# A change to a kernel

A Trainium2 kernel in Tile. Each change is traced through the code before it is run; then its result is given, and at the end why.

## The inputs

From the reference program:

~~~python
kernel_name = 'mk_decoder_postln_d4_seqx_r8_2b7f1e'
~~~

The reference program's inputs, by name, type and shape:

~~~text
x: float32 [8, 56, 256]
ctx_512: float32 [8, 1500, 64]
L0_attn_Wq: float32 [256, 2048]
L0_attn_Wk: float32 [256, 1024]
L0_attn_Wv: float32 [256, 1024]
L0_attn_Wg: float32 [256, 8]
L0_attn_Wc: float32 [2048, 256]
L0_attn_bc: float32 [256]
L0_xattn_Wq: float32 [2048, 256]
L0_xattn_w_kc_q: float32 [16, 128, 192]
L0_xattn_w_kc_kv: float32 [16, 128, 64]
L0_xattn_W_qr: float32 [16, 192, 64]
L0_xattn_W_kr: float32 [16, 64, 64]
L0_xattn_Wo: float32 [256, 2048]
L0_ffn_w_router: float32 [256, 128]
L0_ffn_w_gate: float32 [256, 1024]
L0_ffn_w_up: float32 [256, 1024]
L0_ffn_w_down: float32 [128, 256]
L0_ffn_amplitudes: float32 [128, 8, 2]
L0_ffn_expert_scale: float32 [128]
L0_ffn_shared_w_gate: float32 [256, 256]
L0_ffn_shared_w_up: float32 [256, 256]
L0_ffn_shared_w_down: float32 [256, 256]
L1_attn_q_weight: float32 [256, 256]
L1_attn_k_weight: float32 [256, 256]
L1_attn_v_weight: float32 [256, 256]
L1_attn_o_weight: float32 [256, 256]
L1_attn_q_bias: float32 [256]
L1_attn_k_bias: float32 [256]
L1_attn_v_bias: float32 [256]
L1_attn_o_bias: float32 [256]
L1_xattn_Wq: float32 [256, 256]
L1_xattn_Wkv_expand: float32 [512, 64]
L1_xattn_Wout: float32 [256, 256]
L1_ffn_router_w: float32 [16, 256]
L1_ffn_router_bias: float32 [16]
L1_ffn_Wu: float32 [16, 256, 128]
L1_ffn_Wg: float32 [16, 256, 128]
L1_ffn_Wd: float32 [16, 128, 256]
L1_ffn_Su: float32 [1, 256, 256]
L1_ffn_Sg: float32 [1, 256, 256]
L1_ffn_Sd: float32 [1, 256, 256]
L2_attn_q_w: float32 [256, 256]
L2_attn_kv_w: float32 [128, 256]
L2_attn_c_w: float32 [256, 256]
L2_xattn_Wq: float32 [2048, 256]
L2_xattn_w_kc_q: float32 [16, 128, 192]
L2_xattn_w_kc_kv: float32 [16, 128, 64]
L2_xattn_W_qr: float32 [16, 192, 64]
L2_xattn_W_kr: float32 [16, 64, 64]
L2_xattn_Wo: float32 [256, 2048]
L2_ffn_gate_w: float32 [8, 256]
L2_ffn_w_gate: float32 [8, 128, 256]
L2_ffn_w_up: float32 [8, 128, 256]
L2_ffn_w_down: float32 [8, 256, 128]
L2_ffn_sh_gate: float32 [256, 256]
L2_ffn_sh_up: float32 [256, 256]
L2_ffn_sh_down: float32 [256, 256]
L2_ffn_se_gate_w: float32 [1, 256]
L3_attn_norm_w: float32 [256]
L3_attn_wq: float32 [2048, 256]
L3_attn_wk: float32 [2048, 256]
L3_attn_wv: float32 [2048, 256]
L3_attn_wo: float32 [256, 2048]
L3_attn_qA: float32 [16, 256]
L3_attn_qB: float32 [2048, 16]
L3_attn_kA: float32 [16, 256]
L3_attn_kB: float32 [2048, 16]
L3_attn_vA: float32 [16, 256]
L3_attn_vB: float32 [2048, 16]
L3_attn_oA: float32 [16, 2048]
L3_attn_oB: float32 [256, 16]
L3_xattn_Wq: float32 [2048, 256]
L3_xattn_w_kc_q: float32 [16, 128, 192]
L3_xattn_w_kc_kv: float32 [16, 128, 64]
L3_xattn_W_qr: float32 [16, 192, 64]
L3_xattn_W_kr: float32 [16, 64, 64]
L3_xattn_Wo: float32 [256, 2048]
L3_ffn_router_w: float32 [8, 256]
L3_ffn_wg: float32 [8, 256, 176]
L3_ffn_wu: float32 [8, 256, 176]
L3_ffn_wd: float32 [8, 176, 256]
L3_ffn_sg: float32 [256, 352]
L3_ffn_su: float32 [256, 352]
L3_ffn_sd: float32 [352, 256]
~~~

## The kernel

This version passes the check below. Parts that the changes do not touch are left out, as marked.

~~~python
from contextlib import ExitStack, contextmanager, nullcontext
import numpy as np
import concourse.bass as bass
import concourse.tile as tile
from concourse import bass_isa, mybir
from concourse._compat import with_exitstack
F32 = mybir.dt.float32
BF16 = mybir.dt.bfloat16
U32 = mybir.dt.uint32
AF = mybir.ActivationFunctionType
ALU = mybir.AluOpType
AX = mybir.AxisListType
PSUM = bass.MemoryType.PSUM
NB, S, D = 8, 56, 256
T = NB * S
TT = 112
NT = T // TT
L, DC = 1500, 64
HL = L // 2
KB, NKB = 32, 47
KP = 24
# ... lines 22 to 35 left out
def _consts():
# ... lines 37 to 56 left out
    def tables(n, dim):
        inv = (f(1.0) / f(10000.0) ** (np.arange(0, dim, 2, dtype=f) / f(dim))).astype(f)
        ang = (np.arange(n, dtype=f)[:, None] * inv[None, :]).astype(f)
        return np.sin(ang).astype(f), np.cos(ang).astype(f)
# ... lines 61 to 66 left out
    parts["r2_sin"] = sin[:, pair].T * np.where(p % 2 == 0, -1.0, 1.0).astype(f)[:, None]
    half = 64
    theta = (f(1.0) / f(10000.0) ** (np.arange(half, dtype=f) / f(half))).astype(f)
    ang = (np.arange(S, dtype=f)[:, None] * theta[None, :]).astype(f)
    ang = np.concatenate([ang, ang], axis=-1)
    parts["r3_cos"] = np.cos(ang).astype(f).T
    parts["r3_sin"] = np.sin(ang).astype(f).T * np.where(p < half, -1.0, 1.0).astype(f)[:, None]
    cols, at = [], 0
# ... lines 75 to 80 left out
    sin, cos = (np.repeat(a, 2, axis=-1) for a in tables(L, DC))
    sin = sin * np.where(np.arange(DC) < DC // 2, -1.0, 1.0).astype(f)
    cos, sin = (np.tile(_blocks(a[None]), (4, 1)).reshape(128, 3, 1, -1) for a in (cos, sin))
    rope = np.concatenate([cos, sin], axis=2).reshape(128, -1)
    return np.concatenate(cols, axis=1).astype(f), rope.astype(f)
CONSTS, KV_ROPE = _consts()
def _spread(dk):
    i = np.arange(128) % 32
    head = i if dk == 8 else np.where(i < 16, i % 8 // 4 * 8 + i // 8 * 4 + i % 4, -1)
    return (head[:, None] == np.arange(D)[None, :] // dk).astype(np.float32)
# ... lines 91 to 93 left out
def _beside(*arrays):
    out = []
    for a in arrays:
        a = np.asarray(a)
        a = a.reshape(a.shape[0], -1)
        if a.shape[0] < 128:
            a = np.concatenate([a, np.zeros((128 - a.shape[0], a.shape[1]), a.dtype)])
        out.append(a)
    return np.ascontiguousarray(np.concatenate(out, axis=1))
# ... lines 103 to 105 left out
def _pack(i):
# ... lines 107 to 115 left out
    w["l0a_t"] = _beside(_rows(i[p + "Wg"]), np.broadcast_to(i[p + "bc"], (128, D)))
# ... lines 117 to 129 left out
        w[f"l{n}x_v"] = i[p + "w_kc_kv"].transpose(1, 0, 2).reshape(128, -1)
    p = "L0_ffn_"
    w["l0f_g"] = _groups(i[p + "w_gate"], 512)
    w["l0f_u"] = _groups(i[p + "w_up"], 512)
    w["l0f_1"] = _beside(_rows(i[p + "w_router"]), i[p + "w_down"], _rows(i[p + "shared_w_gate"]))
    w["l0f_2"] = _beside(_rows(i[p + "shared_w_up"]), _rows(i[p + "shared_w_down"]))
    w["l0f_t"] = _beside(i[p + "amplitudes"], i[p + "expert_scale"][:, None])
    p = "L1_attn_"
    names = [p + n + "_weight" for n in "qkvo"]
# ... lines 139 to 145 stand in the diff
    w["l1x_2"] = _beside(kv[:D].T, kv[D:].T, ctx[:, :S].transpose(2, 0, 1).reshape(DC, T))
    w["l1x_t"] = _spread(16)
    p = "L1_ffn_"
    for n, k in (("g", "Wu"), ("u", "Wg")):
        w[f"l1f_{n}"] = _groups(i[p + k].transpose(1, 0, 2).reshape(D, -1), 512)
    w["l1f_d"] = i[p + "Wd"].transpose(1, 0, 2).reshape(128, -1)
    w["l1f_1"] = _beside(_rows(i[p + "Su"][0]), _rows(i[p + "Sg"][0]))
    w["l1f_2"] = _beside(
# ... lines 154 to 160 left out
    w["l2a_1"] = _beside(*[_rows(a.T) for a in (q, swapped(q), k, swapped(k))])
    w["l2a_2"] = _beside(_rows(kv[64:].T), _rows(i[p + "c_w"].T), _spread(16))
# ... lines 163 to 166 left out
    w["l2f_1"] = _beside(_rows(i[p + "sh_gate"].T), _rows(i[p + "sh_up"].T))
    w["l2f_2"] = _beside(
# ... lines 169 to 173 left out
    w["l3a_o"] = _rows(i[p + "wo"].T)
    def lows(parts):
        low = np.zeros((4, 32, 3 * D), np.float32)
        for at, (narrow, wide, n) in zip(low, parts):
# ... lines 178 to 185 left out
    for n, k in (("g", "wg"), ("u", "wu")):
        own = i[p + k].transpose(1, 0, 2).reshape(D, -1)
        w[f"l3f_{n}"] = _groups(np.concatenate([own, i[p + "s" + n], np.zeros((D, 288), own.dtype)], axis=1), 512)
    down = np.concatenate([i[p + "wd"].reshape(-1, D), i[p + "sd"], np.zeros((32, D), np.float32)])
    w["l3f_d"] = _rows(down)
    w["l3f_e"] = (np.arange(96)[:, None] % 32 == np.arange(11 * 128)[None, :] // 176).astype(np.float32)
# ... lines 192 to 201 left out
class Decoder:
    def __init__(self, ctx, tc, ins, out):
        self.tc, self.nc, self.ins, self.out = tc, tc.nc, ins, out
        pool = lambda name, bufs, **k: ctx.enter_context(tc.tile_pool(name=name, bufs=bufs, **k))
# ... lines 206 to 210 left out
        nc.scalar.dma_start(self.C, ins["consts"])
        self.X = self.cpool.tile([TT, NT, D], F32, name="X")
        nc.sync.dma_start(self.X, ins["x"])
        self.xT = self.cpool.tile([128, 2, T], F32, name="xT")
        dram = pool("dram", 1, space=bass.MemoryType.DRAM)
        self.kv = dram.tile([NB * KB, KP * 2 * DC], F32, name="kv")
        self.kvT = dram.tile([NB, 128, KP * KB], F32, name="kvT")
        self.loaded = {}
        self.ident = self.const("ident")
        self.ones = self.const("ones")
        self.idb = self.cpool.tile([128, 128], BF16, name="idb")
        nc.vector.tensor_copy(self.idb, self.ident)
# ... lines 223 to 228 left out
    def const(self, name):
        at, rows, cols = CONST_COLS[name]
        return self.C[:rows, at : at + cols]
# ... lines 232 to 239 left out
    def bank2(self, name):
        return self.ps2.tile([128, 2, 512], F32, tag="ps2", name=name)
    def bank(self, name):
        if self.ps1 is None:
            return self.bank2(name)[:, 0, :]
        return self.ps1.tile([128, 512], F32, tag="ps1", name=name)
# ... lines 246 to 262 left out
    def fields(self, name, *cols):
        (t,), at, out = self.parts(name), 0, []
        for c in cols:
            out.append(t[:, at : at + c])
            at += c
        assert at == t.shape[1], (name, at, t.shape)
        return out
    def heads(self, name, n=128):
        parts = [t.rearrange("p (c m) -> p c m", c=2) for t in self.parts(name)]
        per = parts[0].shape[2] // n
# ... lines 273 to 275 left out
    def rowsets(self, name, n):
        parts = self.parts(name)
        per = parts[0].shape[1] // n
        return lambda j: parts[j // per][:, j % per * n : (j % per + 1) * n]
    def mm(self, out, terms, fixed=False):
        for n, (lhsT, rhs) in enumerate(terms):
            ins = self.nc.tensor.matmul(out, lhsT, rhs, start=n == 0, stop=n == len(terms) - 1)
            if fixed:
                self.tc.keep_in_program_order(ins)
    def ordered(self, call, *args, **kw):
        now = self.nc.cur_bb.bb.instructions
        old = len(now)
        call(*args, **kw)
        now = self.nc.cur_bb.bb.instructions
        assert len(now) > old
        for i in range(old, len(now)):
            before = next((x for x in reversed(now[:i]) if x.engine == now[i].engine), None)
            if before is not None:
                self.tc.add_manual_dep(
                    now[i], before.name, mybir.DependencyInfo(mybir.DependencyClass.NoSync, mybir.DependencyReason.DATA),
                    reason="order",
                )
# ... lines 298 to 304 left out
    def tok(self, t):
        return slice(t * TT, (t + 1) * TT)
    def transpose_x(self, src, dst, scale=None):
# ... lines 308 to 326 left out
    def finish(self, terms_of, twice=False, last=False, early=True, turn=True):
        mv = self.moments()
        for t in range(NT):
            self.add(mv, t, terms_of(t), twice)
            if early and t == NT - 2:
                self.norm(mv, range(NT - 1), last)
        groups = (range(NT - 1), range(NT - 1, NT)) if early else (range(NT),)
        self.norm(mv, groups[-1], last)
        if turn and not last:
            for tiles in groups:
                self.turn_x(tiles)
    def moments(self):
        return self.small.tile([TT, NT, 2], F32, tag="mv", name="mv")
    def add(self, mv, t, terms, twice=False):
        nc, X = self.nc, self.X
        ps = self.bank("ps_y")
# ... lines 343 to 350 left out
    def norm(self, mv, tiles, last=False):
        nc, X, of = self.nc, self.X, slice(tiles[0], tiles[-1] + 1)
# ... lines 353 to 357 left out
    def turn_x(self, tiles, ps=None):
        nc, of = self.nc, slice(tiles[0] * TT, (tiles[-1] + 1) * TT)
# ... lines 360 to 365 left out
    def expanded(self, pool, n):
        sel = pool.tile([n, n, 128], F32, name="sel")
        self.nc.vector.tensor_copy(sel, self.ident[:n, :n].unsqueeze(2).to_broadcast([n, n, 128]))
        return sel
    def expanded3(self, pool, n):
        sel = pool.tile([96, n, 128], BF16, bufs=1, name="sel3")
        self.nc.gpsimd.tensor_copy(sel, self.const("thirds")[:96, :n].unsqueeze(2).to_broadcast([96, n, 128]))
        return sel
    def context(self, pool):
# ... lines 375 to 386 left out
        def rotate(step):
            raw, turn = shaped(loaded[step]), shaped(pool.tile([128, n], F32, bufs=1, name="turn"))
# ... lines 389 to 395 left out
        def store(step):
            third, half = divmod(step, 2)
            own = loaded.pop(step)
            nc.gpsimd.dma_start(self.kv[half * 128 : (half + 1) * 128, third * n : (third + 1) * n], own)
            ps = self.bank2("ps_kvT")
            for j in range(KP // 3):
                ins = nc.tensor.transpose(ps[:, j // 4, j % 4 * 128 : (j % 4 + 1) * 128], own[:, j * 128 : (j + 1) * 128], self.ident)
# ... lines 403 to 415 left out
    def l0_attn(self):
        nc, tc, ident = self.nc, self.tc, self.ident
        wq, wk, wv = (self.heads(f"l0a_{n}") for n in "qkv")
# ... lines 419 to 421 left out
        xT = self.xT
        with tc.tile_pool(name="l0a", bufs=2) as pool, tc.tile_pool(name="ctx", bufs=2) as cpool:
            rotate, store = self.context(cpool)
            yT = pool.tile([128, 16, T], F32, bufs=1, name="yT")
            sel = self.expanded(pool, 8)
# ... lines 427 to 438 left out
            R = 64 + S
            def own(u):
                return slice(0, 64) if u == 0 else slice(64, R)
# ... lines 442 to 448 left out
            made, scored = {}, {}
            nc.gpsimd.tensor_tensor(self.X, self.X, bc[:TT].unsqueeze(1).to_broadcast([TT, NT, D]), ALU.add)
            def products(h):
# ... lines 452 to 456 left out
                kps = self.bank("ps_k")
# ... lines 458 to 481 left out
            def gather(h):
# ... lines 483 to 487 left out
                rec = pool.tile([128, 2, T], F32, name="rec")
# ... lines 489 to 547 left out
    def xattn(self, n):
        nc, tc = self.nc, self.tc
        qrT, krT = self.rowsets(f"l{n}x_r", 192), self.rowsets(f"l{n}x_k", DC)
        kckv, wo = self.rowsets(f"l{n}x_v", DC), self.rowsets(f"l{n}x_o", D)
        with tc.tile_pool(name="xa", bufs=1) as outer:
# ... lines 553 to 565 left out
        for half in range(2):
# ... lines 567 to 591 left out
        for odd, call in enumerate((self.nc.scalar.copy, self.nc.vector.tensor_copy)):
# ... lines 593 to 599 left out
        for odd in range(2):
# ... lines 601 to 608 left out
        xT = self.xT
        kcq = [a.rearrange("p (j k) -> p j k", j=8) for a in self.parts(f"l{n}x_c")]
        wq = [a.rearrange("p (j k m) -> p j k m", j=2, k=2) for a in self.parts(f"l{n}x_q")]
# ... lines 612 to 642 left out
        xT, nc = self.xT, self.nc
        wq, kcq = self.heads(f"l{n}x_q"), self.rowsets(f"l{n}x_c", 192)
# ... lines 645 to 648 left out
        def projected(h):
            ps = self.bank("ps_qh")
            self.mm(ps[:, :T], [(wq(c, h), xT[:, c, :]) for c in range(2)], fixed=True)
            qh = heads[h] = pool.tile([128, T], F32, name="qh")
            nc.scalar.copy(qh, ps[:, :T])
# ... lines 654 to 660 left out
            turn = pool.tile([96, 2, T], F32, name="turn")
# ... lines 662 to 691 left out
    def x_tiles(self, pool, P, qa, wm, kckv, wo, kvs, kvTs, rows_of, columns):
        nc = self.nc
        QL = HL // 2
        NI, NJ, CELL, do = 7, 6, 8 * KB, self.ordered
        mv = self.moments()
        sums, es, diags = {}, {}, {}
        sc4, acc = P[:, 0:4], P[:, 4:8]
# ... lines 699 to 702 left out
        num, other, rec = (pool.tile([128, 512], F32, name=name) for name in ("num", "other", "rec"))
# ... lines 704 to 719 left out
                    sums[b] = pool.tile([128, 8], F32, bufs=3, name="sums")
# ... lines 721 to 739 left out
        def gather(b, j, to=acc):
# ... lines 741 to 762 left out
        def kept(quarter):
            to = wm[:, 2 * quarter : 2 * quarter + 2, :].rearrange("p j (c n) -> p (j c) n", c=2)
# ... lines 765 to 773 left out
        def spread(b):
# ... lines 775 to 786 left out
        def spread_out(rec=rec):
            do(nc.scalar.copy, by_query(rec), by_quarter(acc[:, :, 256:384]))
        def half_of(to, odd, swap, of=acc, quarters=slice(0, 4)):
            mine, its = (slice(DC * o, DC * (o + 1)) for o in (odd, odd ^ swap))
# ... lines 791 to 794 left out
        def place(b, engine, odd, num=num, rec=rec):
# ... lines 796 to 886 left out
        for quarters in (slice(0, 2), slice(2, 4)):
            for odd in range(2):
                half_of(twin, odd, 1, sc4, quarters)
            for odd in range(2):
                mine = slice(DC * odd, DC * (odd + 1))
                a, c = (by_query(x[mine])[:, quarters] for x in (last, twin))
                do(nc.vector.tensor_tensor, a, c, by_quarter(sc4[mine, quarters, 96 * odd : 96 * odd + 128]), ALU.add)
        for odd in range(2):
            place(b, nc.vector, odd, last, inv)
        self.turn_x(range(t), acc[:, 0:2])
        x, ps = self.X[:, t, :], sc4[:TT, 0, 256:512]
# ... lines 898 to 903 left out
    def router(self, pool, w, n, k, eps=0.0, bias=None, best_of_scores=False):
        nc, xT, ident = self.nc, self.xT, self.ident
        small = lambda name, *shape: pool.tile([TT, *shape], F32, bufs=1, name=name)
        ps = self.bank("ps_lg")
# ... lines 908 to 951 left out
        ps = self.bank("ps_comb")
# ... lines 953 to 959 left out
        ps = self.bank2("ps_glu")
# ... lines 961 to 971 left out
    def l0_ffn(self):
# ... lines 973 to 976 left out
        amp, scale = self.fields("l0f_t", 16, 1)
        wr, sg, su, sd = (a.rearrange("p (c n) -> p c n", c=2) for a in (wr, sg, su, sd))
        with tc.tile_pool(name="l0f", bufs=2) as pool:
# ... lines 980 to 1004 left out
    def l1_ffn(self):
# ... lines 1006 to 1009 left out
        sd, wr, bias = self.fields("l1f_2", 512, 32, 16)
        wr, sg, su, sd = (a.rearrange("p (c n) -> p c n", c=2) for a in (wr, sg, su, sd))
        with tc.tile_pool(name="l1f", bufs=2) as pool:
            comb = self.router(pool, wr, 16, 2, bias=bias)
            sel = self.expanded3(pool, 16)
# ... lines 1015 to 1018 left out
            for e in range(16):
                self.glu(pool, h[:, e, :], lambda c: gate(c, e), lambda c: up(c, e), (sel[:, e, :], comb))
            self.finish(
                lambda t: [(h[:, 16 + j, self.tok(t)], sd[:, j, :]) for j in range(2)]
                + [(h[:, e, self.tok(t)], wd(e)) for e in range(16)]
            )
    def l2_ffn(self):
# ... lines 1026 to 1028 left out
        sg, su = self.fields("l2f_1", 512, 512)
        sd, wr, se = self.fields("l2f_2", 512, 16, 256)
        sg, su, sd, wr, se = (a.rearrange("p (c n) -> p c n", c=2) for a in (sg, su, sd, wr, se))
        with tc.tile_pool(name="l2f", bufs=2) as pool:
            comb = self.router(pool, wr, 8, 2)
            sel = self.expanded3(pool, 8)
            ps = self.bank("ps_se")
            self.mm(ps[:, :T], [(se[:, c, :], self.xT[:, c, :]) for c in range(2)])
# ... lines 1037 to 1039 left out
            for j in range(2):
                at = slice(j * 128, (j + 1) * 128)
                self.glu(pool, h[:, 8 + j, :], lambda c: sg[:, c, at], lambda c: su[:, c, at])
                nc.gpsimd.tensor_tensor(h[:, 8 + j, :], h[:, 8 + j, :], sig, ALU.mult)
            for e in range(8):
                self.glu(pool, h[:, e, :], lambda c: gate(c, e), lambda c: up(c, e), (sel[:, e, :], comb))
            self.finish(
                lambda t: [(h[:, 8 + j, self.tok(t)], sd[:, j, :]) for j in range(2)]
                + [(h[:, e, self.tok(t)], wd(e)) for e in range(8)],
                turn=False,
            )
    def l3_ffn(self):
# ... lines 1052 to 1054 left out
        (wr,) = self.fields("l3f_t", 16)
        wr = wr.rearrange("p (c n) -> p c n", c=2)
        with tc.tile_pool(name="l3f", bufs=2) as pool:
# ... lines 1058 to 1061 left out
            sel = lambda j: wide[:, j * 128 : (j + 1) * 128]
# ... lines 1063 to 1065 left out
            for j in (11, 12, 13, *range(11)):
                cut = lambda f: lambda c: f(c, j)[:, : rows(j)]
                self.glu(pool, h[: rows(j), j, :], cut(gate), cut(up), (sel(j), comb) if j < 11 else None)
            self.finish(
                lambda t: [(h[: rows(j), j, self.tok(t)], wd(j)[: rows(j)]) for j in (11, 12, 13, *range(11))], last=True
            )
    def softmax8(self, pool, ps, scale, sums):
# ... lines 1073 to 1078 left out
        nc.vector.tensor_tensor(e4, view, mx.unsqueeze(3).to_broadcast([TT, 2, 4, TT]), ALU.subtract)
        nc.scalar.activation(e, e, AF.Exp, scale=scale)
        nc.vector.tensor_reduce(sums, e, AX.X, ALU.add)
        return e
    def transposed8(self, pool, e):
        nc = self.nc
        ps = self.bank2("ps_pT")
        for j in range(8):
            nc.tensor.transpose(ps[:TT, j // 4, (j % 4) * TT : (j % 4 + 1) * TT], e[:, j, :], self.ident[:TT, :TT])
        eT = pool.tile([TT, 8, TT], F32, name="probT")
        nc.scalar.copy(eT.rearrange("p (u j) k -> p u (j k)", u=2), ps[:TT, :, :T])
        return eT
    def head_values(self, pool, terms, dk, groups=16):
        nc = self.nc
# ... lines 1093 to 1140 stand in the diff
        for e in E:
            nc.gpsimd.memset(e[:, :, S:], 0.0)
        sums = pool.tile([128, NT, 32], F32, bufs=1, name="sums")
# ... lines 1144 to 1150 stand in the diff
        def pe(*args, **kw):
            tc.keep_in_program_order(nc.tensor.matmul(*args, **kw))
        def scores(n):
            t, unit = units[n]
            ps = self.bank2("ps_s")
            if causal:
                for r in range(2):
                    pe(ps[:, r, :T], idb, later, start=True, stop=False)
            for c, at in ((unit, slice(0, T)),) if dk == 8 else ((0, slice(0, T // 2)), (1, slice(T // 2, T))):
                for r in range(2):
                    rows = slice(64 * r, 64 * r + 64)
                    for u in range(2):
                        pe(
                            ps[64 * u : 64 * u + 64, r, at], q[rows, c, 2 * t + u, :],
                            KX[rows, c, 2 * t + u].rearrange("p j s -> p (j s)"), start=not causal, stop=not causal or at.stop == T,
# ... lines 1166 to 1171 left out
            nc.vector.tensor_tensor(e4, view, mx.unsqueeze(3).to_broadcast([128, 2, 8, S]), ALU.subtract)
            nc.scalar.activation(e[:, :, :S], e[:, :, :S], AF.Exp, scale=scale)
            nc.vector.tensor_reduce(sums[:, t, 16 * unit : 16 * unit + 16], e[:, :, :S], AX.X, ALU.add)
        ets = {}
        def turned(n):
            e = E[n % 3].rearrange("p (j i) k -> p j (i k)", i=2)
            eT = ets[n] = pool.tile([128, 8, 2, S], F32, name="eT")
            for r in range(2):
                ps = self.bank("ps_eT")
                for j in range(4):
                    tc.keep_in_program_order(nc.tensor.transpose(ps[:, j * 128 : (j + 1) * 128], e[:, 4 * r + j, :], ident))
                of = ps.rearrange("p (j q) -> p j q", q=64)[:, :, :S]
                nc.scalar.copy(eT[:, 4 * r : 4 * r + 4].rearrange("p j u q -> p (j u) q"), of)
        def outputs(n):
            t, unit = units[n]
            eT = ets.pop(n)
            for u in range(2):
                b = 2 * t + u
                for j in range(8):
                    r = j // 4
                    if dk == 8:
                        c, group, of, first, last = unit, 2 * r + j % 4 // 2, 8 * unit + j, j % 2 == 0, j % 2 == 1
                    else:
                        c, group, first, last = j % 4 // 2, 2 * r + j % 2, True, True
                        of = 4 * c + group
                    pe(
# ... lines 1198 to 1223 stand in the diff
        r = pool.tile(list(s.shape), F32, bufs=1, name="r" + name)
        nc.vector.reciprocal(r, s)
        nc.vector.tensor_tensor(out, x, r.unsqueeze(2).to_broadcast(list(x.shape)), ALU.mult)
        nc.vector.tensor_scalar(out, out, ROUND, ROUND, ALU.add, ALU.subtract)
        nc.vector.tensor_scalar(out, out, 7.0, -8.0, ALU.min, ALU.max)
        nc.vector.tensor_tensor(out, out, s.unsqueeze(2).to_broadcast(list(x.shape)), ALU.mult)
    def decompose(self, pool, src, res):
        nc, ident = self.nc, self.ident
        G = T // 32
        tile_ = lambda name, *n: pool.tile([128, *n], F32, bufs=1, name=name)
        x = src.rearrange("p c (g k) -> p (c g) k", k=32)
        y = res.rearrange("p c (g k) -> p (c g) k", k=32)
        lo, mid, cmax = tile_("lo", 2 * G), tile_("mid", 2 * G), tile_("cmax", 2 * G)
        top_ = tile_("hi", 2 * G)
        nc.vector.tensor_reduce(top_, x, AX.X, ALU.max)
        nc.vector.tensor_reduce(lo, x, AX.X, ALU.min)
        nc.vector.tensor_tensor(mid, top_, lo, ALU.add)
        nc.vector.tensor_scalar_mul(mid, mid, 0.5)
        nc.vector.tensor_tensor(cmax, top_, mid, ALU.subtract)
        nc.vector.tensor_tensor(lo, mid, lo, ALU.subtract)
        nc.vector.tensor_tensor(cmax, cmax, lo, ALU.max)
        t1, top = tile_("t1", G), pool.tile([G, 1], F32, bufs=1, name="top")
        nc.vector.tensor_tensor(t1, cmax[:, :G], cmax[:, G:], ALU.max)
        ps = self.bank("ps_top")
        nc.tensor.transpose(ps[:G, :128], t1, ident)
        nc.vector.tensor_tensor(y, x, mid.unsqueeze(2).to_broadcast([128, 2 * G, 32]), ALU.subtract)
        nc.vector.tensor_reduce(top, ps[:G, :128], AX.X, ALU.max)
        ps = self.bank("ps_tmax")
        nc.tensor.transpose(ps[:, :G], top.to_broadcast([G, 128]), ident[:G, :G])
        tmax = tile_("tmax", 2, G)
        nc.vector.tensor_copy(tmax, ps[:, :G].unsqueeze(1).to_broadcast([128, 2, G]))
        tmax = tmax.rearrange("p c g -> p (c g)")
        f, over = tile_("f", 2 * G), tile_("over", 2 * G, 7)
        steps = self.const("doubling").unsqueeze(1).to_broadcast([128, 2 * G, 7])
        nc.vector.tensor_tensor(over, tmax.unsqueeze(2).to_broadcast([128, 2 * G, 7]), steps, ALU.mult)
        nc.vector.tensor_tensor(over, over, cmax.unsqueeze(2).to_broadcast([128, 2 * G, 7]), ALU.is_lt)
        nc.vector.tensor_tensor(over, over, steps, ALU.mult)
        nc.vector.tensor_reduce(f, over, AX.X, ALU.add)
        nc.vector.tensor_scalar_add(f, f, 2.0**-7)
        nc.vector.tensor_tensor(f, f, tmax, ALU.mult)
        nc.vector.tensor_scalar(f, f, 1.0 / 7.0, 1e-9, ALU.mult, ALU.max)
        self.qdq(pool, y, y, f, "x")
        return mid
    def l1_attn(self):
        nc, tc, ident = self.nc, self.tc, self.ident
        G = T // 32
        nat = [a.rearrange("p (a n) -> p a n", a=4) for a in self.parts("l1a_n")]
        wT_ = [a.rearrange("p (m c n) -> p m c n", m=2, c=2) for a in self.parts("l1a_w")]
# ... lines 1272 to 1277 stand in the diff
                s = wp.tile([128, 8], F32, name="ws")
                dq = wp.tile([128, 8, D], F32, name="dq")
                for k in range(2):
                    nc.vector.tensor_reduce(s[:, 4 * k : 4 * k + 4], nat[k], AX.X, ALU.max, apply_absolute_value=True)
                    self.behind(self.mark)
                nc.vector.tensor_scalar(s, s, 1.0 / 7.0, 1e-9, ALU.mult, ALU.max)
                for k in range(2):
                    self.qdq(wp, dq[:, 4 * k : 4 * k + 4, :], nat[k], s[:, 4 * k : 4 * k + 4], f"w{k}")
                for m in range(4):
                    ps = self.bank2("ps_dT")
                    for c in range(2):
                        for o in range(2):
                            nc.tensor.transpose(
                                ps[:, c, o * 128 : (o + 1) * 128], dq[:, 2 * m + o, c * 128 : (c + 1) * 128], ident
# ... lines 1292 to 1364 stand in the diff
        w4 = [a for two in w4 for a in two]
        wv, wo, spread = self.fields("l2a_2", 128, 512, D)
        wv, wo = (a.rearrange("p (c n) -> p c n", c=2) for a in (wv, wo))
        tab = [self.const(n).unsqueeze(1).to_broadcast([128, NB, S]) for n in ("r2_cos", "r2_sin")]
        with tc.tile_pool(name="l2a", bufs=2) as pool:
            view = lambda a: a.rearrange("p (b s) -> p b s", b=NB)
            q, k = self.head_queries(pool), pool.tile([128, 2, T], F32, bufs=1, name="k")
            for m in (1, 0):
                for o in range(2):
                    d = [pool.tile([128, T], F32, name=f"d{j}") for j in range(2)]
                    ps = self.bank2("ps_qk2")
                    for j in range(2):
                        at = slice(o * 128, (o + 1) * 128)
                        self.mm(ps[:, j, :T], [(w4[2 * m + j][:, c, at], xT[:, c, :]) for c in range(2)])
# ... lines 1379 to 1390 stand in the diff
        low = [(a[:, : 2 * D], a[:, 2 * D :]) for a in self.parts("l3a_l") + self.parts("l3a_lo")]
        (nw,) = self.fields("l3a_t", 2)
        R = 64 + S
        def own(u):
            return slice(0, 64) if u == 0 else slice(64, R)
        def cols(b):
            return slice(b * S, b * S + (64 if b % 2 == 0 else S))
        def pe(*args, **kw):
            tc.keep_in_program_order(nc.tensor.matmul(*args, **kw))
        def summed(out, terms):
            for n, (lhsT, rhs) in enumerate(terms):
                pe(out, lhsT, rhs, start=n == 0, stop=n == len(terms) - 1)
        def merged(group, half, two, double=True):
            wide, narrow = low[group]
            parts = (2 * two, 2 * two + 1)
            if double:
                ps = self.bank2("ps_low")
                banks = [ps[:, n, :] for n in range(2)]
            else:
                banks = [self.bank("ps_low1") for _ in range(2)]
            for j in range(2 if group == 3 else 1):
                for part, bank in zip(parts, banks):
                    rows = slice(32 * part, 32 * part + 16)
                    if group == 3:
                        at = slice(j * D, (j + 1) * D)
                        terms = [(wide[rows, (2 * half + j) * 128 : (2 * half + j + 1) * 128], narrow[rows])]
                    else:
                        at = slice(0, 512)
                        terms = [(narrow[rows, half * 128 : (half + 1) * 128], wide[rows])]
                    self.mm(bank[:, at], terms, fixed=True)
            def added():
                for part, bank in zip(parts, banks):
                    k, n = ("o", part) if group == 3 else LOWS[group][part]
                    to = w[k][n][:, half * 512 : (half + 1) * 512]
                    self.ordered(nc.vector.scalar_tensor_tensor, to, bank, 1.0 / 16.0, to, ALU.mult, ALU.add)
# ... lines 1426 to 1428 left out
        with tc.tile_pool(name="l3a", bufs=2) as pool:
            yT = pool.tile([128, 16, T], F32, bufs=1, name="yT")
            hT = pool.tile([128, 2, T], F32, bufs=1, name="hT")
            V = pool.tile([128, NB, 8, 128], F32, bufs=1, name="V")
            E = [pool.tile([128, NT, 2, 64], F32, bufs=1, name=f"E{n}") for n in range(2)]
# ... lines 1434 to 1436 left out
            with tc.tile_pool(name="l3n", bufs=1) as np_:
# ... lines 1438 to 1448 left out
                self.transpose_x(hx, hT, scale=nw)
            cos4 = self.const("r3_cos").unsqueeze(1).unsqueeze(1).to_broadcast([128, 2, NB, S])
            sin = self.const("r3_sin").unsqueeze(1).to_broadcast([128, 2 * NB, S])
            qks, soft, ets = {}, {}, {}
            def products(h, later=False):
                ps = self.bank2("ps_qk3")
                for j, k in enumerate("qk"):
                    summed(ps[:, j, :T], [(head(k, c, h), hT[:, c, :]) for c in range(2)])
                sw = pool.tile([128, 2, T], F32, name="sw")
                nc.scalar.copy(sw[:64], ps[64:, :, :T])
                nc.scalar.copy(sw[64:], ps[:64, :, :T])
                qk = qks[h] = pool.tile([128, 2, T], F32, bufs=4, name="qk3")
                def rotated():
                    view = lambda a: a.rearrange("p j (b s) -> p j b s", b=NB)
                    flat = sw.rearrange("p j (b s) -> p (j b) s", b=NB)
                    for args in ((view(qk), view(ps[:, :, :T]), cos4), (flat, flat, sin)):
                        if later:
                            self.ordered(nc.vector.tensor_tensor, *args, ALU.mult)
                        else:
                            nc.vector.tensor_tensor(*args, ALU.mult)
# ... lines 1469 to 1472 left out
            def values(b):
                ps = self.bank2("ps_v3")
                for part in range(4):
                    wv = w["v"][part].rearrange("p (c x y n) -> p c x y n", c=2, x=2, y=2)
                    for i in range(2):
                        rows, at = (own(0), cols(b)) if i == 0 and b % 2 == 0 else (slice(64 * i, 64 * i + S), slice(b * S, b * S + S))
                        summed(ps[rows, part // 2, part % 2 * D : (part % 2 + 1) * D], [(hT[:, c, at], wv[:, c, :, i, :]) for c in range(2)])
                to = V[:, b].rearrange("p (z x) n -> p z (x n)", z=2)
                if b % 2 == 0:
                    nc.scalar.copy(to[:R], ps[:R])
                else:
                    nc.scalar.copy(to[:S], ps[:S])
                    nc.vector.tensor_copy(to[64:R], ps[64:R])
            def scores(n):
# ... lines 1487 to 1498 left out
                mx, sums = pool.tile([128, 8], F32, name="mx3"), pool.tile([128, 8], F32, name="sums3")
# ... lines 1500 to 1506 left out
            def turned(n):
                ps = self.bank("ps_eT")
                for t in range(NT):
                    of = E[n % 2][:R, t].rearrange("p i k -> p (i k)")
                    tc.keep_in_program_order(nc.tensor.transpose(ps[:, t * 128 : t * 128 + R], of, ident[:R, :R]))
                eT = ets[n] = pool.tile([128, NT, 2, S], F32, name="eT3")
                of = ps.rearrange("p (t u q) -> p (t u) q", u=2, q=64)[:, :, :S]
# ... lines 1514 to 1549 left out
            wo = lambda h: w["o"][h // 4][:, h % 4 * D : (h % 4 + 1) * D]
# ... lines 1551 to 1582 left out
def kernel(**inputs):
# ... lines 1584 to 1587 left out
    ins = {k: nc.dram_tensor(f"in_{k}", a.shape, mybir.dt.from_np(a.dtype), kind="ExternalInput").ap() for k, a in arrays.items()}
# ... lines 1589 to 1593 left out
~~~

## The check

Each version is built for the chip and then run in the instruction-level simulator with its race detector on. The run must end, and the outputs must be finite and agree with the reference within bounds. A version can fail by a data race, a semaphore race, a deadlock, NaN or inf, wrong values, a read of memory that it has not written, or a refusal by the build. The simulator fills memory that was never written with NaN and refuses most reads of bytes that still belong to an earlier tile. Tile gives a tile its slot at its first write; tiles of one tag take their slots in the order in which the code first writes them, while other ready work may be reordered; a deadlock over slots is found when the kernel is built.

## Change 1, to the kernel above

~~~diff
--- before.py
+++ after.py
@@ -139,7 +139,7 @@
     w["l1a_n"] = _beside(*[_rows(i[n]) for n in names])
     w["l1a_w"] = _beside(*[_rows(i[n].T) for n in names])
     w["l1a_b"] = np.concatenate([i[p + n + "_bias"] for n in "qkvo"])[None, :]
-    w["l1a_s"] = _beside(_spread(8), (np.arange(T)[None, :] // 32 == np.arange(T // 32)[:, None]).astype(np.float32))
+    w["l1a_s"] = _beside(_spread(8), (np.arange(T)[None, :] // 32 == np.arange(128)[:, None] % 32).astype(np.float32))
     p = "L1_xattn_"
     kv = i[p + "Wkv_expand"]
     w["l1x_1"] = _beside(_rows(i[p + "Wq"].T), _rows(i[p + "Wout"].T))
@@ -1093,48 +1093,51 @@
         n, per = groups * dk // 2, 4
         VX = pool.tile([128, NB, 128 // dk, 32], F32, bufs=1, name="VX")
         nc.gpsimd.memset(VX, 0.0)
-        for g in range(NB // per):
+        def made(g):
+            if g * per >= NB:
+                return VX
             ps = self.bank("ps_v")
             for i in range(per):
                 both = [terms(g * per + i, odd) for odd in range(2)]
                 for k in range(len(both[0])):
                     for odd in range(2):
                         lhsT, rhs = both[odd][k]
-                        nc.tensor.matmul(
+                        ins = nc.tensor.matmul(
                             ps[odd * 64 : odd * 64 + S, i * n : (i + 1) * n], lhsT, rhs,
                             start=k == 0, stop=k == len(both[0]) - 1,
                         )
+                        self.tc.keep_in_program_order(ins)
             for odd in range(2):
                 rows = slice(odd * 64, odd * 64 + S)
-                copy = nc.vector.tensor_copy if odd else nc.scalar.copy
                 to, of = VX[rows, g * per : (g + 1) * per], ps[rows, : per * n]
                 if dk == 8:
                     to = to.rearrange("p b (x y) n -> p (b x) y n", y=2)
                     of = of.rearrange("p (z y n) -> p z y n", y=2, n=8)
                     for y in range(2):
                         at = 16 * y + 8 * odd
-                        copy(to[:, :, y, at : at + 8], of[:, :, y, :])
+                        nc.scalar.copy(to[:, :, y, at : at + 8], of[:, :, y, :])
                 else:
                     same = 16 // groups
                     to = to.rearrange("p b (x y) n -> p (b x) y n", y=same)[:, :, :, 16 * odd : 16 * odd + 16]
                     of = of.rearrange("p (z n) -> p z n", n=16).unsqueeze(2).to_broadcast([S, per * groups // 2, same, 16])
-                    copy(to, of)
-        return VX
-    def head_keys(self, pool, k, dk):
-        nc, n = self.nc, 64 // dk
+                    nc.scalar.copy(to, of)
+            return VX
+        return made
+    def head_keys(self, pool, dk):
+        n = 64 // dk
         KX = pool.tile([128, 2, NB, n, S], F32, bufs=1, name="KX")
-        hm = self.const(f"hm{dk}").unsqueeze(1).unsqueeze(3).to_broadcast([128, NB // 2, n, S])
-        for half in range(2):
-            bs = slice(half * NB // 2, (half + 1) * NB // 2)
-            for c in range(2):
-                of = k[:, c, :].rearrange("p (b s) -> p b s", s=S)[:, bs].unsqueeze(2).to_broadcast([128, NB // 2, n, S])
-                (nc.gpsimd if half else nc.vector).tensor_tensor(KX[:, c, bs], of, hm, ALU.mult)
-        return KX
+        hm = self.const(f"hm{dk}").unsqueeze(1).unsqueeze(3).to_broadcast([128, 2, n, S])
+        def made(unit, of_, engine):
+            t, cs = (unit // 2, (unit % 2,)) if dk == 8 else (unit, range(2))
+            for c in cs:
+                of = of_(c).rearrange("p (b s) -> p b s", s=S)[:, 2 * t : 2 * t + 2]
+                engine.tensor_tensor(KX[:, c, 2 * t : 2 * t + 2], of.unsqueeze(2).to_broadcast([128, 2, n, S]), hm, ALU.mult)
+        return KX, made
     def head_queries(self, pool):
         q = pool.tile([128, 2, NB, 64], F32, bufs=1, name="qP")
         self.nc.gpsimd.memset(q[:, :, :, S:], 0.0)
         return q
-    def small_heads(self, pool, q, KX, VX, dk, causal, scale, spread, oT):
+    def small_heads(self, pool, q, KX, keys, values, dk, causal, scale, spread, oT):
         nc, tc, ident = self.nc, self.tc, self.ident
         units = [(t, c) for t in range(NT) for c in range(2 if dk == 8 else 1)]
         E = [pool.tile([128, 16, 64], F32, bufs=1, name=f"E{n}") for n in range(3)]
@@ -1144,7 +1147,6 @@
         if dk == 16:
             nc.gpsimd.memset(sums[:, :, 16:], 1.0)
         acc = self.psa.tile([128, 2, 512], F32, name="ps_o")
-        num = pool.tile([128, 2, T], F32, bufs=1, name="num")
         if causal:
             idb = self.idb
             later = self.masks["m_later"].unsqueeze(1).to_broadcast([128, 8, S])
@@ -1198,26 +1200,34 @@
                         acc[32 * group : 32 * group + 32, c, b * S : (b + 1) * S], VX[:, b, of, :], eT[:, j, u, :],
                         start=first, stop=last,
                     )
+        per = len(units) // NT
+        keys(0)
         scores(0)
         for n in range(len(units)):
             if n + 1 < len(units):
+                if not n:
+                    keys(1)
                 scores(n + 1)
+            if n < 2:
+                VX = values(n)
             turned(n)
             if n:
                 outputs(n - 1)
+            if n and n + 1 < len(units):
+                keys(n + 1)
+            if n % per == per - 1:
+                nc.vector.reciprocal(sums[:, n // per], sums[:, n // per])
         outputs(len(units) - 1)
-        rec = sums.rearrange("p t i -> p (t i)")
-        nc.vector.reciprocal(rec, rec)
+        num = pool.tile([128, 2, T], F32, bufs=1, name="num")
+        nc.scalar.copy(num, acc[:, :, :T])
         ps = self.bank("ps_rec")
-        nc.tensor.transpose(ps[:, :128], rec, ident)
-        recT = pool.tile([128, NT, 2, S], F32, bufs=1, name="recT")
-        of = ps[:, :128].rearrange("p (u q) -> p u q", u=2)[:, :, :S]
         for t in range(NT):
-            nc.vector.tensor_scalar_mul(recT[:, t], of, self.const("blocks")[:, t : t + 1])
-        nc.scalar.copy(num, acc[:, :, :T])
+            tc.keep_in_program_order(nc.tensor.transpose(ps[:32, t * 128 : (t + 1) * 128], sums[:, t], ident))
+        recT = pool.tile([32, NT * 2, S], F32, bufs=1, name="recT")
+        nc.vector.tensor_copy(recT, ps[:32].rearrange("p (u q) -> p u q", q=64)[:, :, :S])
         for c in range(2):
             ps = self.bank("ps_den")
-            self.mm(ps[:, :T], [(spread[:, c * 128 : (c + 1) * 128], recT.rearrange("p t u q -> p (t u q)"))])
+            self.mm(ps[:, :T], [(spread[:32, c * 128 : (c + 1) * 128], recT.rearrange("p u q -> p (u q)"))])
             nc.vector.tensor_tensor(oT[:, c, :], ps[:, :T], num[:, c, :], ALU.mult)
     def qdq(self, pool, out, x, s, name):
         nc = self.nc
@@ -1272,6 +1282,8 @@
         wT = lambda m, c: wT_[m // 2][:, m % 2, c, :]
         (bias,) = self.parts("l1a_b")
         spread, sel = self.fields("l1a_s", D, T)
+        self.l1x = ExitStack()
+        self.l1x_pool = self.l1x.enter_context(tc.tile_pool(name="l1x", bufs=2))
         with tc.tile_pool(name="l1a", bufs=2) as pool:
             dT = pool.tile([128, 4, 2, D], F32, bufs=1, name="dT")
             with tc.tile_pool(name="l1w", bufs=1) as wp:
@@ -1292,73 +1304,95 @@
                             )
                     nc.scalar.copy(dT[:, m], ps[:, :, :D])
             res = pool.tile([128, 2, T], F32, bufs=1, name="res")
-            def middles(mid, first, n):
-                out = pool.tile([128, n, D], F32, bufs=1, name="gb")
-                nc.gpsimd.memset(out, 0.0)
+            def middles(mid, ms):
+                out = pool.tile([128, D], F32, bufs=1, name="gb")
                 ps = self.bank2("ps_gb")
-                for j in range(n):
-                    self.mm(
-                        ps[:G, j // 2, j % 2 * D : (j % 2 + 1) * D],
-                        [(mid[:, c * G : (c + 1) * G], wT(first + j, c)) for c in range(2)]
-                        + [(self.ones[:1, :G], bias[:, (first + j) * D : (first + j + 1) * D])],
-                        fixed=True,
-                    )
-                for j in range(0, n, 2):
-                    m = min(2, n - j)
-                    nc.scalar.copy(out[:G, j : j + m, :].rearrange("p j n -> p (j n)"), ps[:G, j // 2, : m * D])
-                return out
+                banks = [ps[:, 0], ps[:, 1], self.bank("ps_gb1") if len(ms) > 2 else None]
+                for k in range(3):
+                    for j, m in enumerate(ms):
+                        of = bias[:, m * D : (m + 1) * D]
+                        lhsT, rhs = (self.ones[:1, :G], of) if k == 2 else (mid[:, k * G : (k + 1) * G], wT(m, k))
+                        self.ordered(nc.tensor.matmul, banks[j][32 * j : 32 * j + G, :D], lhsT, rhs, start=k == 0, stop=k == 2)
+                for j in range(len(ms)):
+                    nc.scalar.copy(out[32 * j : 32 * j + G], banks[j][32 * j : 32 * j + G, :D])
+                return lambda j: (out[32 * j : 32 * j + G], sel[32 * j : 32 * j + G])
             mid = self.decompose(pool, self.xT, res)
-            gb = middles(mid, 0, 3)
             q, k = self.head_queries(pool), pool.tile([128, 2, T], F32, bufs=1, name="k")
-            for m in (1, 0):
-                ps = self.bank2("ps_q1")
-                for o in range(2):
-                    at = slice(o * 128, (o + 1) * 128)
-                    self.mm(ps[:, o, :T], [(dT[:, m, c, at], res[:, c, :]) for c in range(2)] + [(gb[:, m, at], sel)])
-                    if m:
-                        nc.scalar.copy(k[:, o, :], ps[:, o, :T])
-                    else:
-                        nc.scalar.copy(q[:, o, :, :S], ps[:, o, :T].rearrange("p (b s) -> p b s", s=S))
-            KX = self.head_keys(pool, k, 8)
+            gb = middles(mid, (1, 0, 2))
+            KX, made = self.head_keys(pool, 8)
+            def projected(j, m, o):
+                ps, at, (mine, sel_) = self.bank("ps_q1"), slice(o * 128, (o + 1) * 128), gb(j)
+                self.mm(ps[:, :T], [(dT[:, m, c, at], res[:, c, :]) for c in range(2)] + [(mine[:, at], sel_)], fixed=True)
+                if j:
+                    nc.scalar.copy(q[:, o, :, :S], ps[:, :T].rearrange("p (b s) -> p b s", s=S))
+                return ps
+            def keyed(o):
+                ps = projected(0, 1, o)
+                made(o, lambda c: ps[:, :T], nc.vector)
+                nc.scalar.copy(k[:, o, :], ps[:, :T])
+            def keys(n):
+                if n == 0:
+                    keyed(0)
+                    projected(1, 0, 0)
+                    keyed(1)
+                    for m in (2, 4, 6):
+                        made(m, lambda c: k[:, c, :], nc.gpsimd)
+                elif n == 1:
+                    projected(1, 0, 1)
+                elif n % 2:
+                    made(n, lambda c: k[:, c, :], nc.vector)
             def value_terms(b, odd):
                 at = slice(b * S, (b + 1) * S)
                 own = lambda a: a.rearrange("p (x y n) -> p x y n", y=2, n=8)[:, :, odd, :]
-                return [(res[:, c, at], own(dT[:, 2, c, :])) for c in range(2)] + [(sel[:, at], own(gb[:, 2, :]))]
-            VX = self.head_values(pool, value_terms, 8, 32)
+                mine, sel_ = gb(2)
+                return [(res[:, c, at], own(dT[:, 2, c, :])) for c in range(2)] + [(sel_[:, at], own(mine))]
+            values = self.head_values(pool, value_terms, 8, 32)
             oT = pool.tile([128, 2, T], F32, bufs=1, name="oT1")
-            self.small_heads(pool, q, KX, VX, 8, False, 8.0**-0.5, spread, oT)
+            self.small_heads(pool, q, KX, keys, values, 8, False, 8.0**-0.5, spread, oT)
+            self.l1x_context()
             res2 = pool.tile([128, 2, T], F32, bufs=1, tag="res", name="res2")
             mid = self.decompose(pool, oT, res2)
-            gb2 = middles(mid, 3, 1)
+            mine, sel_ = middles(mid, (3,))(0)
             self.finish(
                 early=False,
-                terms_of=lambda t: [(res2[:, c, self.tok(t)], dT[:, 3, c, :]) for c in range(2)] + [(sel[:, self.tok(t)], gb2[:, 0, :])]
+                terms_of=lambda t: [(res2[:, c, self.tok(t)], dT[:, 3, c, :]) for c in range(2)] + [(sel_[:, self.tok(t)], mine)]
             )
+    def l1x_context(self):
+        nc, pool = self.nc, self.l1x_pool
+        wk, wv, cT = self.fields("l1x_2", D, D, T)
+        k = pool.tile([128, 2, T], F32, bufs=1, name="k")
+        ps = self.bank2("ps_k")
+        for o in range(2):
+            self.mm(ps[:, o, :T], [(wk[:DC, o * 128 : (o + 1) * 128], cT[:DC, :])], fixed=True)
+        nc.scalar.copy(k, ps[:, :, :T])
+        def value_terms(b, odd):
+            own = wv[:DC, :].rearrange("p (x y n) -> p x y n", y=2, n=16)[:, :, odd, :]
+            return [(cT[:DC, b * S : (b + 1) * S], own)]
+        values = self.head_values(pool, value_terms, 16)
+        for g in range(2):
+            values(g)
+        self.l1x_made = k, values
     def l1_xattn(self):
-        nc, tc, xT = self.nc, self.tc, self.xT
+        nc, xT = self.nc, self.xT
         wq, wo = self.fields("l1x_1", 512, 512)
-        wk, wv, cT = self.fields("l1x_2", D, D, T)
         wq, wo = (a.rearrange("p (c n) -> p c n", c=2) for a in (wq, wo))
         (spread,) = self.fields("l1x_t", D)
-        with tc.tile_pool(name="l1x", bufs=2) as pool:
+        with self.l1x, self.tc.tile_pool(name="l1q", bufs=2) as pool:
+            k, values = self.l1x_made
+            KX, made = self.head_keys(pool, 16)
+            for n in range(NT):
+                made(n, lambda c: k[:, c, :], nc.vector)
             q = self.head_queries(pool)
-            k = pool.tile([128, 2, T], F32, bufs=1, name="k")
-            qps, kps = self.bank2("ps_q"), self.bank2("ps_k")
-            for o in range(2):
-                self.mm(kps[:, o, :T], [(wk[:DC, o * 128 : (o + 1) * 128], cT[:DC, :])])
-            nc.scalar.copy(k, kps[:, :, :T])
-            KX = self.head_keys(pool, k, 16)
-            def value_terms(b, odd):
-                own = wv[:DC, :].rearrange("p (x y n) -> p x y n", y=2, n=16)[:, :, odd, :]
-                return [(cT[:DC, b * S : (b + 1) * S], own)]
-            VX = self.head_values(pool, value_terms, 16)
+            ps = self.bank2("ps_q")
             for o in range(2):
                 at = slice(o * 128, (o + 1) * 128)
-                self.mm(qps[:, o, :T], [(wq[:, c, at], xT[:, c, :]) for c in range(2)])
-                nc.scalar.copy(q[:, o, :, :S], qps[:, o, :T].rearrange("p (b s) -> p b s", s=S))
-            oT = pool.tile([128, 2, T], F32, bufs=1, name="oT")
-            self.small_heads(pool, q, KX, VX, 16, True, 0.25, spread, oT)
-            self.finish(lambda t: [(oT[:, c, self.tok(t)], wo[:, c, :]) for c in range(2)], early=False)
+                self.mm(ps[:, o, :T], [(wq[:, c, at], xT[:, c, :]) for c in range(2)], fixed=True)
+                nc.scalar.copy(q[:, o, :, :S], ps[:, o, :T].rearrange("p (b s) -> p b s", s=S))
+            self.headed(pool, q, KX, lambda n: None, lambda n: values(2), spread, wo)
+    def headed(self, pool, q, KX, keys, values, spread, wo, **kw):
+        oT = pool.tile([128, 2, T], F32, bufs=1, name="oT")
+        self.small_heads(pool, q, KX, keys, values, 16, True, 0.25, spread, oT)
+        self.finish(lambda t: [(oT[:, c, self.tok(t)], wo[:, c, :]) for c in range(2)], early=False, **kw)
     def l2_attn(self):
         nc, tc, xT = self.nc, self.tc, self.xT
         w4 = [self.heads_of(a) for a in self.parts("l2a_1")]
@@ -1379,12 +1413,13 @@
                         nc.vector.tensor_tensor(view(d[j]), view(ps[:, j, :T]), tab[j], ALU.mult)
                     to = view(k[:, o, :]) if m else q[:, o, :, :S]
                     nc.gpsimd.tensor_tensor(to, view(d[0]), view(d[1]), ALU.add)
-            KX = self.head_keys(pool, k, 16)
+            KX, made = self.head_keys(pool, 16)
+            for n in range(NT):
+                made(n, lambda c: k[:, c, :], nc.gpsimd if n > 1 else nc.vector)
+            keys = lambda n: None
             terms = lambda b, odd: [(xT[:, c, b * S : (b + 1) * S], wv[:, c, :]) for c in range(2)]
-            VX = self.head_values(pool, terms, 16, 8)
-            oT = pool.tile([128, 2, T], F32, bufs=1, name="oT2")
-            self.small_heads(pool, q, KX, VX, 16, True, 0.25, spread, oT)
-            self.finish(lambda t: [(oT[:, c, self.tok(t)], wo[:, c, :]) for c in range(2)], early=False, turn=False)
+            values = self.head_values(pool, terms, 16, 8)
+            self.headed(pool, q, KX, keys, values, spread, wo, turn=False)
     def l3_attn(self):
         nc, tc, ident, X = self.nc, self.tc, self.ident, self.X
         w = {n: self.parts(f"l3a_{n}") for n in "qkvo"}
~~~

### Trace

1. The diff, hunk by hunk.
   - `_pack`: the `sel` half of `l1a_s` gains rows, its test now `% 32` over 128 partitions.
   - `head_values`: returns `made(g)`, one call per four batches. Matmuls are pinned in order, copies go to scalar, and tag `ps_v` and tile `VX` are touched.
   - `head_keys`: returns `KX` and `made(unit, of_, engine)`, which writes two batches of `KX` per call.
   - `small_heads`: takes `keys` and `values`, called inside the unit loop. The reciprocal moves into the loop, `num` is allocated later, and the transpose of `sums` goes per `t` into `ps[:32]`. `recT` becomes `[32, 8, 56]`.
   - `l1_attn`: opens `l1x` early. `middles` places group j at partitions 32*j, and q, k and `KX` are made step by step.
   - `l1x_context`, `l1_xattn`, `headed`, `l2_attn`: k and values of the cross attention are made earlier, and the callers are adapted.

2. The `sel` constant. T = 448, so `T // 32` = 14. Row 32*j+g holds `T // 32 == g` for g = 0..13, because `np.arange(128)[:, None] % 32` repeats every 32 rows. Rows with remainder 14..31 are zero. The slice `sel[32 * j : 32 * j + G]` is thus the old 14-row table at bases 0, 32 and 64. Its width is still T, so `self.fields("l1a_s", D, T)` adds up.

3. `middles(mid, (1, 0, 2))`. Three banks are used, `ps[:, 0]`, `ps[:, 1]` and `ps_gb1`. Group j writes `banks[j][32 * j : 32 * j + G, :D]`, 256 fp32 columns, inside one 2 KiB bank. Each bank holds one open group: k=0 has `start`, k=1 none, k=2 `stop`. The interleaving over j therefore clears no other group's bits; the Trainium skill's PSUM page puts that clearing per bank and quadrant. The copies write rows 0..13, 32..45 and 64..77 of `gb`, and the returned lambda exposes only those rows. The old memset is not missed. With `(3,)`, the list has `None` in third place and is never indexed there.

4. Do the operands meet on partitions? In `projected`, `mine` and `sel_` both start at 32*j with 14 rows, a legal 0/32/64 base. j=0 is m=1 (k), j=1 is m=0 (q), j=2 is m=2 (values). `keyed` calls `projected(0, 1, o)` and q uses `projected(1, 0, o)`, and `value_terms` uses `gb(2)`. The pairings agree. Row tile 32 or 64 is the only narrow row tile in its accumulation; the other terms are 128 rows deep and pinned in order.

5. `head_values`. For dk=8, groups=32: n = 32*8/2 = 128, per = 4, and `ps_v` uses 4*128 = 512 columns, one bank. Odd rows 64..119 and even rows 0..55 lie in different quadrants, so interleaved `start` flags do not meet. `made(0)` covers batches 0..3 and `made(1)` covers 4..7. `made(2)` has 8 >= 8 and returns `VX`. In the loop, `if n < 2: VX = values(n)` runs at n=0 and n=1, before `outputs(0)` at n=1. Values are in time, and `VX` is a local that the `outputs` closure sees.

6. `head_keys(pool, 8)`. `made(unit, ...)` has `t, cs = (unit // 2, (unit % 2,))` and writes only `KX[:, c, 2 * t : 2 * t + 2]`. The eight units are all the writes `KX` gets; the old whole-tile fill is gone. Each `scores(n)` reads `KX[rows, c, 2 * t + u]` with `(t, unit) = units[n]`, i.e. t = n//2, c = n%2. So unit n must be made before `scores(n)` is issued in the code; Tile derives its dependences from the traced order of accesses.

7. Who makes which unit:
   - `keys(0)`: `keyed(0)` makes unit 0, `keyed(1)` makes unit 1, and the loop `for m in (2, 4, 6)` makes units 2, 4 and 6 on gpsimd.
   - `keys(1)`: only `projected(1, 0, 1)`, the second half of q.
   - even n from 2 on: nothing.
   - `elif n % 2`: `made(n, ...)`, so units 3, 5 and 7 come from `keys(3)`, `keys(5)` and `keys(7)`.

8. The loop by hand, eight units.
   - Before: `keys(0)`, `scores(0)` reads unit 0. Written.
   - n=0: `keys(1)`, `scores(1)` reads c=1, t=0. Unit 1 was made in `keys(0)`, and q half 1 by `keys(1)`. Written.
   - n=1: `scores(2)` reads c=0, t=1. Made in `keys(0)`. At the end `if n and n + 1 < len(units): keys(n + 1)` calls `keys(2)`, which does nothing.
   - n=2: `scores(3)` comes first in the body and reads `KX[rows, 1, 2]` and `KX[rows, 1, 3]`. `keys(3)` comes at the end of this same trip.
   Has anything else written c=1, batches 2 and 3? `keyed(1)` wrote batches 0 and 1 only, and the gpsimd loop wrote c=0 only. Nothing has. The read precedes its write in program order.

9. Can scheduling repair it? No. With the read traced first, the later vector write in `keys(3)` is ordered after it as a write-after-read. `scores(3)` uses `pe`, which passes its matmul through `keep_in_program_order`. The stale operand is met on every schedule. The same holds at n=4 (`scores(5)` before `keys(5)`) and n=6 (`scores(7)` before `keys(7)`).

10. What lies in those bytes? `KX` is `[128, 2, NB, n, S]` with n = 8, or 2*8*8*56*4 = 28672 bytes per partition. It takes its slot at `keyed(0)`'s first write in pool `l1a`, in the third quarter of the decoder's life, after L0 and the `l1w` tiles have used SBUF. The region either still belongs to an earlier tile, which the simulator refuses, or was never written.

11. The remaining places. In `small_heads`, the reciprocal at `n % per == per - 1` has per=2 for dk=8. At n=1 it covers `sums[:, 0]`, filled by `scores(0)` and `scores(1)`; for dk=16, per=1, and columns 16.. are memset to 1.0. Transposes write `ps[:32, t * 128 : (t + 1) * 128]`, 512 columns in all. `recT` has u = 2t+u, matching batch order, and `spread[:32]` holds every head once since `_spread` repeats by 32. Sound.

12. Correction to the wording of step 10: "third quarter" is not needed and not shown. `l1_attn` belongs to the second layer's self-attention, and what counts is only that the region has not been written through `KX`.

13. The dk=16 users. `l1_xattn` and `l2_attn` run `made(n, ...)` for n in 0..3, both c, before `small_heads`, and pass a `keys` that does nothing. The late call is harmless there. `l1x` opens before `l1a` and closes after `l1q`, so the pools nest. `k` and the cross values live in `l1x` until then.

14. Weighing: one fault, certain on every schedule, first met in `l1_attn` when `scores(3)` streams `KX` for channel half 1, batches 2 and 3, one trip before `keys(3)` fills them. The forecast is a read of memory not written by this tile. NaN from untouched bytes is the lesser alternative, and stale finite data giving wrong values is less likely still.

Verdict before the run: it reads memory that it has not written, or goes out of bounds (chance of passing: 3 in 100).

### Result

The version read memory that it had not written, or went out of bounds.

~~~text
RuntimeError: Attempt to read data for sbuf tensor KX_4185 (id: 368) accessed memory that's potentially conflicting with
  - kv2_3527 (line 681, id: 292)
~~~

## Trying a fix

Step 8 found this fault: `scores(3)` runs before `keys(3)`. The message names its operand, `KX_4185` (id 368), and the older tile `kv2_3527` (line 681, id 292) on the unwritten bytes, step 10's first alternative. `keys` must run two units ahead.

~~~diff
--- before.py
+++ after.py
@@ -1214,6 +1214,6 @@
             if n:
                 outputs(n - 1)
-            if n and n + 1 < len(units):
-                keys(n + 1)
+            if n and n + 2 < len(units):
+                keys(n + 2)
             if n % per == per - 1:
                 nc.vector.reciprocal(sums[:, n // per], sums[:, n // per])
~~~

The trips n=1, 3 and 5 now end with `keys(3)`, `keys(5)` and `keys(7)`, each just before the trip whose `scores` reads that unit. Units 0, 1, 2, 4 and 6 are made earlier as before, and no call repeats. The patch adds no tile and no PSUM use; the dk=16 callers pass an empty `keys`. The remaining risk is a second fault that the stopped run hid, such as one in the early-made cross-attention tiles, but the traced counts and pairings there hold. Chance of passing: 93 in 100.

The patched version passed the check.

The run confirms the order: `keys(3)`, `keys(5)` and `keys(7)` now precede their scores, and the read of `KX` is no longer refused. The patch cures the fault and gives up no part of the change; it was not run on a chip. The first try's "`keys` must run two units ahead" is too strong: in the printed code, `keys(n + 1)` placed before `scores(n + 1)` in the same trip would also write in time.

## Why change 1 failed

The deciding rule, from the check's text, is that the simulator refuses most reads of bytes that still belong to an earlier tile. Before the change, `head_keys` filled the whole of `KX` before `small_heads` began, so the order inside the loop could not matter. The message names no instruction; by the printed code the first read of an unwritten part of `KX` is that of `scores(3)` in `l1_attn`, and the patch, which moves only the `keys` calls, bears this out. A chip would be harmed too (not run): by the code, the matmul multiplies queries by whatever those bytes hold.

The trace in hindsight. The forecast was right, and steps 8 and 9 decided it.

Step 14 is false in "one trip before `keys(3)` fills them": both calls are in trip n=2, as step 8 itself says. Step 10's "third quarter of the decoder's life" was unsupported; step 12 withdrew it. Two slips of naming decided nothing: step 1 calls `ps_v` a tag, while `bank` passes it only as the tile's name and the tag is `ps1` or `ps2`; and step 2's `T // 32 == g` should read `np.arange(T)[None, :] // 32 == g`, since `T // 32` is 14.

The result settles step 10's open choice in favour of bytes of an earlier tile, whose allocation stands in left-out lines, so its name could not be foretold. Step 14 kept NaN and wrong values open; the refused read closes both. The pass of the patched version showed no second fault behind this one.

To carry over. When a whole-tile fill is split into pieces made inside a software-pipelined loop, list for each piece the trip and position of its write and of its first read, including the trips whose pieces are not preloaded.
